# Attention pass: the row-bias arithmetic is folded into the second half's logits step on VectorE, and a larger share of the logit add goes to GpSimd

A Trainium2 kernel in raw Bass, reviewed for correctness before it was run.

## The reference

~~~python
import numpy as np
import jax
import jax.numpy as jnp
def _softmax(x, axis=-1):
    return jax.nn.softmax(x, axis=axis)
def _gelu(x):
    return jax.nn.gelu(x, approximate=True)
def _silu(x):
    return jax.nn.silu(x)
def _sigmoid(x):
    return jax.nn.sigmoid(x)
def _layernorm(x, axis=-1, eps=1e-05):
    m = jnp.mean(x, axis=axis, keepdims=True)
    v = jnp.var(x, axis=axis, keepdims=True)
    return (x - m) / jnp.sqrt(v + eps)
def _scatter_add(tgt, idx, src, axis=0):
    return tgt.at[idx].add(src)
def _segment_sum(src, seg, n):
    return jax.ops.segment_sum(src, seg, n)
kernel_name = 'mk_adj_ffn_d2_adj_r2_3308dd'
def setup_inputs(seed: int=0):
    np.random.seed(seed)
    _w = jnp.asarray
    def _rec_inputs():
        import jax
        import jax.numpy as jnp
        _gk = jax.random.key(seed)
        x = -0.0005207 + 1.001 * jax.random.normal(jax.random.fold_in(_gk, 1), (4096, 128), jnp.float32)
        _w = (1.0 + jnp.arange(4096, dtype=jnp.float32)) ** (-0.5)
        _w = _w / _w.mean()
        _pij = jnp.clip(0.000488281 * _w[:, None] * _w[None, :], 0.0, 1.0)
        _a = jax.random.uniform(jax.random.fold_in(_gk, 2), (4096, 4096)) < _pij
        adj = _a.astype(jnp.int32)
        return (x, adj)
    x, adj = _rec_inputs()
    def _L0_gnn_setup():
        import jax, jax.numpy as jnp
        import numpy as np
        N, D = (4096, 128)
        NEG_BIG = -9000000000000000.0
        key = jax.random.key(seed)
        k1, k2, k3 = jax.random.split(key, 3)
        h = jax.random.normal(k1, (N, D), dtype=jnp.float32)
        adj = jax.random.randint(k2, (N, N), 0, 2, dtype=jnp.int32)
        bound = np.sqrt(6.0 / (2 * D + 1)).astype(np.float32)
        a = jax.random.uniform(k3, (2 * D, 1), dtype=jnp.float32, minval=-bound, maxval=bound)
        return {'h': h, 'adj': adj, 'a': a}
    _L0_gnn_all = _L0_gnn_setup()
    _L0_gnn_in = {k: v for k, v in _L0_gnn_all.items() if k in ('a',)}
    del _L0_gnn_all
    def _L0_ffn_setup():
        import jax, jax.numpy as jnp
        import numpy as np
        N_EXPERTS = 8
        TOP_K = 2
        key = jax.random.key(seed)
        ks = jax.random.split(key, 5)
        B, T, C, E, H = (8, 1024, 128, 8, 341)
        scale = 1.0 / np.sqrt(C)
        return {'x': jax.random.normal(ks[0], (B, T, C), dtype=jnp.float32), 'router_w': jax.random.normal(ks[1], (E, C), dtype=jnp.float32) * scale, 'w1': jax.random.normal(ks[2], (E, H, C), dtype=jnp.float32) * scale, 'w2': jax.random.normal(ks[3], (E, C, H), dtype=jnp.float32) * (1.0 / np.sqrt(H)), 'w3': jax.random.normal(ks[4], (E, H, C), dtype=jnp.float32) * scale}
    _L0_ffn_all = _L0_ffn_setup()
    _L0_ffn_in = {k: v for k, v in _L0_ffn_all.items() if k in ('router_w', 'w1', 'w2', 'w3')}
    del _L0_ffn_all
    def _L1_gnn_setup():
        import jax, jax.numpy as jnp
        import numpy as np
        N = 4096
        IN_F = 128
        OUT_F = 128
        ALPHA = 0.2
        NEG_INF = -1000000000000.0
        def _xavier(key, shape, gain=1.414):
            fan_in, fan_out = (shape[0], shape[1])
            bound = gain * np.sqrt(6.0 / (fan_in + fan_out))
            return jax.random.uniform(key, shape, jnp.float32, -bound, bound)
        key = jax.random.key(seed)
        k1, k2, k3, k4 = jax.random.split(key, 4)
        inp = jax.random.normal(k1, (N, IN_F), jnp.float32)
        adj = jax.random.randint(k2, (N, N), 0, 2, jnp.int32)
        W = _xavier(k3, (IN_F, OUT_F))
        a = _xavier(k4, (2 * OUT_F, 1))
        return {'inp': inp, 'adj': adj, 'W': W, 'a': a}
    _L1_gnn_all = _L1_gnn_setup()
    _L1_gnn_in = {k: v for k, v in _L1_gnn_all.items() if k in ('W', 'a')}
    del _L1_gnn_all
    def _L1_ffn_setup():
        import jax, jax.numpy as jnp
        import numpy as np
        C = 128
        HID = 512
        E = 8
        TEMP = 1.0
        key = jax.random.key(seed)
        ks = jax.random.split(key, 7)
        x = jax.random.normal(ks[0], (8, 8192, C), dtype=jnp.float32)
        W1 = jax.random.normal(ks[1], (C, HID), dtype=jnp.float32) * 0.02
        b1 = jnp.zeros((HID,), dtype=jnp.float32)
        Wg = jax.random.normal(ks[2], (HID, E), dtype=jnp.float32) * 0.02
        bg = jnp.zeros((E,), dtype=jnp.float32)
        Wd = jax.random.normal(ks[3], (E, HID, C), dtype=jnp.float32) * 0.02
        bd = jnp.zeros((E, C), dtype=jnp.float32)
        return {'x': x, 'W1': W1, 'b1': b1, 'Wg': Wg, 'bg': bg, 'Wd': Wd, 'bd': bd}
    _L1_ffn_all = _L1_ffn_setup()
    _L1_ffn_in = {k: v for k, v in _L1_ffn_all.items() if k in ('W1', 'b1', 'Wg', 'bg', 'Wd', 'bd')}
    del _L1_ffn_all
    return {'x': x, 'adj': adj, 'L0_gnn_a': _L0_gnn_in['a'], 'L0_ffn_router_w': _L0_ffn_in['router_w'], 'L0_ffn_w1': _L0_ffn_in['w1'], 'L0_ffn_w2': _L0_ffn_in['w2'], 'L0_ffn_w3': _L0_ffn_in['w3'], 'L1_gnn_W': _L1_gnn_in['W'], 'L1_gnn_a': _L1_gnn_in['a'], 'L1_ffn_W1': _L1_ffn_in['W1'], 'L1_ffn_b1': _L1_ffn_in['b1'], 'L1_ffn_Wg': _L1_ffn_in['Wg'], 'L1_ffn_bg': _L1_ffn_in['bg'], 'L1_ffn_Wd': _L1_ffn_in['Wd'], 'L1_ffn_bd': _L1_ffn_in['bd']}
def reference(x, adj, L0_gnn_a, L0_ffn_router_w, L0_ffn_w1, L0_ffn_w2, L0_ffn_w3, L1_gnn_W, L1_gnn_a, L1_ffn_W1, L1_ffn_b1, L1_ffn_Wg, L1_ffn_bg, L1_ffn_Wd, L1_ffn_bd):
    import jax
    import jax.numpy as jnp
    def _L0_gnn_ref(h, adj, a):
        import jax, jax.numpy as jnp
        import numpy as np
        N, D = (4096, 128)
        NEG_BIG = -9000000000000000.0
        d = h.shape[1]
        h1 = h @ a[:d]
        h2 = h @ a[d:]
        e = jax.nn.leaky_relu(h1 + h2.T, negative_slope=0.01)
        attention = jnp.where(adj > 0, e, NEG_BIG)
        attention = jax.nn.softmax(attention, axis=1)
        return attention @ h
    def _L0_ffn_ref(x, router_w, w1, w2, w3):
        import jax, jax.numpy as jnp
        import numpy as np
        N_EXPERTS = 8
        TOP_K = 2
        B, T, C = x.shape
        flat = x.reshape(-1, C)
        logits = flat @ router_w.T
        probs = jax.nn.softmax(logits, axis=-1)
        topk_probs, topk_idx = jax.lax.top_k(probs, TOP_K)
        topk_probs = topk_probs / (jnp.sum(topk_probs, axis=-1, keepdims=True) + 1e-09)
        onehot = jax.nn.one_hot(topk_idx, N_EXPERTS, dtype=flat.dtype)
        gates = jnp.einsum('nk,nke->ne', topk_probs, onehot)
        h1 = jnp.einsum('nc,ehc->neh', flat, w1)
        h3 = jnp.einsum('nc,ehc->neh', flat, w3)
        h = jax.nn.silu(h1) * h3
        y = jnp.einsum('neh,ech->nec', h, w2)
        out = jnp.einsum('ne,nec->nc', gates, y)
        return out.reshape(B, T, C)
    def _L1_gnn_ref(inp, adj, W, a):
        import jax, jax.numpy as jnp
        import numpy as np
        N = 4096
        IN_F = 128
        OUT_F = 128
        ALPHA = 0.2
        NEG_INF = -1000000000000.0
        def _xavier(key, shape, gain=1.414):
            fan_in, fan_out = (shape[0], shape[1])
            bound = gain * np.sqrt(6.0 / (fan_in + fan_out))
            return jax.random.uniform(key, shape, jnp.float32, -bound, bound)
        h = inp @ W
        a1 = a[:OUT_F, 0]
        a2 = a[OUT_F:, 0]
        s1 = h @ a1
        s2 = h @ a2
        e = jax.nn.leaky_relu(s1[:, None] + s2[None, :], negative_slope=ALPHA)
        att = jnp.where(adj > 0, e, NEG_INF)
        att = jax.nn.softmax(att, axis=1)
        h_prime = att @ h
        return jax.nn.elu(h_prime)
    def _L1_ffn_ref(x, W1, b1, Wg, bg, Wd, bd):
        import jax, jax.numpy as jnp
        import numpy as np
        C = 128
        HID = 512
        E = 8
        TEMP = 1.0
        orig_shape = x.shape
        xf = x.reshape(-1, orig_shape[-1])
        H = jax.nn.gelu(xf @ W1 + b1, approximate=False)
        probs = jax.nn.softmax((H @ Wg + bg) / TEMP, axis=-1)
        assign = jnp.argmax(probs, axis=-1)
        out = jnp.zeros_like(xf)
        for e in range(Wd.shape[0]):
            y = H @ Wd[e] + bd[e]
            sel = (assign == e)[:, None]
            out = out + jnp.where(sel, probs[:, e:e + 1] * y, 0.0)
        return out.reshape(orig_shape)
    x = x + _L0_gnn_ref(_layernorm(x, axis=-1), adj, L0_gnn_a)
    x = x + _L0_ffn_ref(_layernorm(x, axis=-1)[None], L0_ffn_router_w, L0_ffn_w1, L0_ffn_w2, L0_ffn_w3)[0]
    x = x + _L1_gnn_ref(_layernorm(x, axis=-1), adj, L1_gnn_W, L1_gnn_a)
    x = x + _L1_ffn_ref(_layernorm(x, axis=-1)[None], L1_ffn_W1, L1_ffn_b1, L1_ffn_Wg, L1_ffn_bg, L1_ffn_Wd, L1_ffn_bd)[0]
    return x
_drawn_inputs = setup_inputs
def setup_inputs(seed=0):
    import zlib
    import numpy as np
    out = dict(_drawn_inputs(seed))
    spreads = {'L1_ffn_b1': (0.0, 0.8), 'L1_ffn_bg': (0.0, 0.673), 'L1_ffn_bd': (0.0, 0.8)}
    factors = {'L1_ffn_W1': 6.3, 'L1_ffn_Wg': 6.088, 'L1_ffn_Wd': 8.0}
    for name, (base, spread) in spreads.items():
        noise = np.random.default_rng([zlib.crc32(name.encode()), seed]).standard_normal(out[name].shape)
        drawn = base * np.exp(spread * noise) if base else spread * noise
        out[name] = jnp.asarray(drawn.astype(out[name].dtype))
    for name, factor in factors.items():
        out[name] = (out[name] * factor).astype(out[name].dtype)
    return out
~~~

## The kernel before

This version passed the check below.

Parts that the change does not touch are left out, as marked.

~~~python
from contextlib import ExitStack
import concourse.bass as bass
from concourse import mybir
F32 = mybir.dt.float32
F32R = mybir.dt.float32r
BF16 = mybir.dt.bfloat16
I32 = mybir.dt.int32
ALU = mybir.AluOpType
ACT = mybir.ActivationFunctionType
AX = mybir.AxisListType
P = 128
N = 4096
C = 128
TILES = N // P
GROUP = 4
GROUPS = TILES // GROUP
GN = GROUP * P
HALF = N // 2
EPS = 1e-5
MASKED = 2.0 ** 100
E8 = 8
HID0 = 341
ROWS0 = E8 * HID0
CH0 = -(-ROWS0 // P)
PAD0 = CH0 * P
HID1 = 512
CH1 = HID1 // P
POOL_ADDS = HALF // 2
def wait(eng, sem, value):
    if not isinstance(value, int) or value > 0:
        eng.wait_ge(sem, value)
def wait_apart(eng, sem, value, passed):
    eng.wait_ge(sem, value)
    eng.sem_inc(passed, 1)
class Chain:
    def __init__(self, eng, sem, base):
        self.eng, self.sem, self.base, self.n = eng, sem, base, 0
    def __call__(self, instruction):
        instruction.then_inc(self.sem, 1)
        self.n += 1
        self.eng.wait_ge(self.sem, self.base + self.n)
def prepare(nc, tag, passed, x_sb, ident, power, hrow, s1, s2b, a_rep, a1, w):
    with ExitStack() as ctx:
        def sem(name):
            return ctx.enter_context(nc.semaphore(tag + name))
        def buf(name, shape, dt=F32):
            return ctx.enter_context(nc.sbuf_tensor(tag + name, shape, dt))
        def psum(name, shape):
            return ctx.enter_context(nc.psum_tensor(tag + name, shape, F32))
        stats = buf("stats", [P, 2, GROUP, 6])
        mv = buf("mv", [P, 2, GROUP, 2])
        rstd = buf("rstd", [P, 2, GROUP])
        xn = buf("xn", [P, 2, GROUP, C])
        xT = buf("xT", [P, 2, GN])
        hT = buf("hT", [P, 2, GN])
        ps_t = psum("ps_t", [P, 2, GN])
        ps_s2 = psum("ps_s2", [P, 2, GN])
        ps_s1 = psum("ps_s1", [P, 2, GN])
        ps_hT = psum("ps_hT", [P, GN])
        ps_h = psum("ps_h", [P, GN])
        chain = sem("chain")
        var_ready = sem("var_ready")
        eps_added = sem("eps_added")
        rstd_ready = sem("rstd_ready")
        xn_ready = sem("xn_ready")
        turned = sem("turned")
        xT_ready = sem("xT_ready")
        hT_made = sem("hT_made")
        h_made = sem("h_made")
        hT_ready = sem("hT_ready")
        h_ready = sem("h_ready")
        s_made = sem("s_made")
        s_kept = sem("s_kept")
        block = ctx.enter_context(nc.Block())
        def tile(g, k):
            return x_sb[:, bass.ds(g * GROUP + k, 1), :].rearrange("p a c -> p (a c)")
        def groups(eng, step):
            step(0, 0)
            step(1, 1)
            with eng.Fori(1, GROUPS // 2 - 1) as j:
                step(2 * j, 0)
                step(2 * j + 1, 1)
            step(GROUPS - 2, 0)
            step(GROUPS - 1, 1)
        @block.vector
        def _(dve):
            def statistics(g, b):
                for k in range(GROUP):
                    last = nc.vector.bn_stats(stats[:, b, k, :], tile(g, k))
                last.then_inc(chain, 1)
                wait_apart(dve, chain, 2 * g + 1, passed[0])
                for k in range(GROUP):
                    last = nc.vector.bn_aggr(mv[:, b, k, :], stats[:, b, k, :])
                last.then_inc(chain, 1)
                dve.wait_ge(chain, 2 * g + 2)
                nc.vector.tensor_copy(rstd[:, b, :], mv[:, b, :, 1]).then_inc(var_ready, 1)
            def scale(g, b):
                dve.wait_ge(rstd_ready, g + 1)
                wait(dve, turned, g - 1)
                if w is None:
                    wait(dve, h_ready, g - 1)
                for k in range(GROUP):
                    last = nc.vector.tensor_scalar(xn[:, b, k, :], tile(g, k), mv[:, b, k, 0:1], rstd[:, b, k:k + 1],
                                                   ALU.subtract, ALU.mult)
                last.then_inc(xn_ready, 1)
            def keep(g, b):
                dve.wait_ge(s_made, g + 1)
                nc.vector.tensor_copy(s1[:, bass.ds(g * GROUP, GROUP)], ps_s1[:, b, 0:GROUP])
                nc.vector.tensor_copy(s2b[:, bass.ds(g * GN, GN)], ps_s2[:, b, :]).then_inc(s_kept, 1)
            def step(g, b):
                if not (isinstance(g, int) and g == GROUPS - 1):
# ... lines 112 to 122 left out
        def _(pool):
            def step(g, b):
                wait_apart(pool, var_ready, g + 1, passed[1])
                nc.gpsimd.tensor_scalar(rstd[:, b, :], rstd[:, b, :], EPS, None, ALU.add).then_inc(eps_added, 1)
                pool.wait_ge(eps_added, g + 1)
                nc.gpsimd.tensor_tensor(rstd[:, b, :], rstd[:, b, :], power[:, 0:GROUP], ALU.pow).then_inc(rstd_ready, 1)
            groups(pool, step)
        @block.scalar
        def _(act):
# ... lines 132 to 135 left out
            def step(g, b):
                rows = hrow[:, bass.ds(g * GROUP, GROUP), :]
                if w is None:
                    act.wait_ge(xn_ready, g + 1)
# ... lines 140 to 181 left out
def attend(nc, tag, passed, adj, x_sb, ident, hrow, s1, s2b, slope, elu):
    with ExitStack() as ctx:
        def sem(name):
            return ctx.enter_context(nc.semaphore(tag + name))
        def buf(name, shape, dt=F32):
            return ctx.enter_context(nc.sbuf_tensor(tag + name, shape, dt))
        adj_in = buf("adj_in", [P, 4, HALF], I32)
        mask = buf("mask", [P, 2, HALF], BF16)
        t = buf("t", [P, 2, HALF])
        r = buf("r", [P, 2, HALF])
        p = buf("p", [P, 4, HALF])
        pT = buf("pT", [P, 8, GN])
        oT = buf("oT", [P, 2, P])
        neg_s1 = buf("neg_s1", [P, TILES])
        half_max = buf("half_max", [P, 2])
        m_col = buf("m_col", [P, 3])
        bias = buf("bias", [P, 2])
        half_sum = buf("half_sum", [P, 2 * TILES])
        row_sum = buf("row_sum", [P, 1])
# ... lines 201 to 204 left out
        ps_pT = [ctx.enter_context(nc.psum_tensor(f"{tag}ps_pT{m}", [P, GN], F32)) for m in range(4)]
        ps_o = [ctx.enter_context(nc.psum_tensor(f"{tag}ps_o{m}", [P, GN], F32)) for m in range(2)]
        ps_row = [ctx.enter_context(nc.psum_tensor(f"{tag}ps_row{m}", [P, GN], F32)) for m in range(2)]
# ... lines 208 to 213 left out
        w_dve = sem("w_dve")
        bias_chain = sem("bias_chain")
        sum_chain = sem("sum_chain")
        elu_chain = sem("elu_chain")
        bias_ready = sem("bias_ready")
        p_ready = sem("p_ready")
        turned = sem("turned")
# ... lines 221 to 229 left out
        def _(sp):
            def load(i, pair, parity):
                for q in range(2):
                    k = 2 * parity + q
                    wait(sp, mask_ready, 2 * i + q - 3)
                    sp.dma_start(adj_in[:, k, :], adj[bass.ds(i * P, P), q * HALF:(q + 1) * HALF]).then_inc(adj_landed[k], 16)
            load(0, 0, 0)
            load(1, 0, 1)
# ... lines 238 to 243 left out
        def _(pool):
            def make_mask(i, pair, parity, q):
                wait(pool, t_done, 2 * i + q - 1)
                wait_apart(pool, adj_landed[2 * parity + q], 16 * pair + 16, passed[1])
                nc.gpsimd.tensor_scalar(mask[:, q, :], adj_in[:, 2 * parity + q, :], -1.0, MASKED, ALU.add,
                                        ALU.mult).then_inc(mask_ready, 1)
            def add(i, parity, q):
                h = 2 * i + q
                pool.wait_ge(r_ready, h + 1)
                slot_free(pool, h)
                nc.gpsimd.tensor_tensor(p[:, 2 * parity + q, 0:POOL_ADDS], t[:, q, 0:POOL_ADDS], r[:, q, 0:POOL_ADDS],
                                        ALU.add).then_inc(w_pool, 1)
            def step(i, pair, parity):
                for q in range(2):
                    if not (isinstance(i, int) and i == 0):
                        add(i - 1, 1 - parity, q)
                    make_mask(i, pair, parity, q)
            step(0, 0, 0)
            step(1, 0, 1)
            step(2, 1, 0)
            with pool.Fori(1, TILES // 2 - 1) as j:
                step(2 * j + 1, j, 1)
                step(2 * j + 2, j + 1, 0)
            step(TILES - 1, TILES // 2 - 1, 1)
            add(TILES - 1, 1, 0)
            add(TILES - 1, 1, 1)
        @block.scalar
        def _(act):
            def exponential(i, parity, q):
                h = 2 * i + q
                act.wait_ge(bias_ready, i + 1)
                act.wait_ge(w_pool, h + 1)
                act.wait_ge(w_dve, h + 1)
                slot = p[:, 2 * parity + q, :]
                nc.scalar.activation(slot, slot, ACT.Exp, bias=bias[:, parity:parity + 1], scale=slope,
                                     accum_out=half_sum[:, bass.ds(h, 1)]).then_inc(p_ready, 1)
            def moves(i, q):
                for m in range(4):
                    act.wait_ge(turned, 8 * i + 4 * q + m + 1)
                    wait(act, block_used, 8 * i - 8 + 4 * q + m + 1)
                    nc.scalar.copy(pT[:, 4 * q + m, :], ps_pT[m][:, :]).then_inc(moved, 1)
            def take_oT(i, parity):
                act.wait_ge(block_used, 8 * i + 8)
                wait(act, o_row, i - 1)
                nc.scalar.copy(oT[:, parity, :], ps_o[parity][:, 0:P]).then_inc(oT_ready, 1)
            def y_exponential(i, parity):
                act.wait_ge(y_ready, i + 1)
                nc.scalar.activation(y_exp[:, parity, :], y_neg[:, parity, :], ACT.Exp).then_inc(y_exped, 1)
            def step(i, parity, before=1):
                exponential(i, parity, 0)
                if before >= 1:
                    moves(i - 1, 1)
                exponential(i, parity, 1)
                moves(i, 0)
                if before >= 1:
                    take_oT(i - 1, 1 - parity)
                if elu and before >= 3:
                    y_exponential(i - 3, 1 - parity)
            for i in range(4):
                step(i, i % 2, before=i)
            with act.Fori(2, TILES // 2) as j:
                step(2 * j, 0, before=3)
                step(2 * j + 1, 1, before=3)
            moves(TILES - 1, 1)
            take_oT(TILES - 1, 1)
            if elu:
                for i in range(TILES - 3, TILES):
                    y_exponential(i, i % 2)
        @block.vector
        def _(dve):
            def logits(i, parity, q):
                h = 2 * i + q
                cols = slice(q * HALF, (q + 1) * HALF)
                wait(dve, w_pool, h - 1)
                wait_apart(dve, mask_ready, h + 1, passed[0])
                nc.vector.tensor_tensor_reduce(t[:, q, :], mask[:, q, :], s2b[:, cols], 1.0, -3.0e38,
                                               ALU.add, ALU.max, half_max[:, q:q + 1]).then_inc(t_done, 1)
                dve.wait_ge(t_done, h + 1)
                nc.vector.tensor_scalar(r[:, q, :], t[:, q, :], neg_s1[:, bass.ds(i, 1)], (1 - slope) / slope,
                                        ALU.max, ALU.mult).then_inc(r_ready, 1)
                dve.wait_ge(r_ready, h + 1)
                slot_free(dve, h)
                nc.vector.tensor_tensor(p[:, 2 * parity + q, POOL_ADDS:HALF], t[:, q, POOL_ADDS:HALF], r[:, q, POOL_ADDS:HALF],
                                        ALU.add).then_inc(w_dve, 1)
            def biases(i, parity):
                link = Chain(dve, bias_chain, 3 * i)
                one = s1[:, bass.ds(i, 1)]
                link(nc.vector.tensor_tensor(m_col[:, 0:1], half_max[:, 0:1], half_max[:, 1:2], ALU.max))
                link(nc.vector.tensor_tensor(m_col[:, 1:2], m_col[:, 0:1], one, ALU.add))
                link(nc.vector.scalar_tensor_tensor(m_col[:, 2:3], m_col[:, 1:2], slope, m_col[:, 1:2], ALU.mult, ALU.max))
                nc.vector.tensor_tensor(bias[:, parity:parity + 1], one, m_col[:, 2:3], ALU.subtract).then_inc(bias_ready, 1)
            def finish(i, parity):
                row = x_sb[:, bass.ds(i, 1), :].rearrange("p a c -> p (a c)")
                out = ps_row[parity][:, 0:C]
                dve.wait_ge(p_ready, 2 * i + 2)
                link = Chain(dve, sum_chain, 2 * i)
                link(nc.vector.tensor_tensor(row_sum[:, :], half_sum[:, bass.ds(2 * i, 1)], half_sum[:, bass.ds(2 * i + 1, 1)],
                                             ALU.add))
                link(nc.vector.reciprocal(inv_sum[:, :], row_sum[:, :]))
                dve.wait_ge(o_row, i + 1)
                if not elu:
                    nc.vector.scalar_tensor_tensor(row, out, inv_sum[:, 0:1], row, ALU.mult, ALU.add).then_inc(o_taken, 1)
                    return
                nc.vector.tensor_scalar(y[:, parity, :], out, inv_sum[:, 0:1], None, ALU.mult).then_inc(o_taken, 1)
                dve.wait_ge(o_taken, i + 1)
                nc.vector.tensor_scalar(y_neg[:, parity, :], y[:, parity, :], 0.0, None, ALU.min).then_inc(y_ready, 1)
            def finish_elu(i, parity):
                row = x_sb[:, bass.ds(i, 1), :].rearrange("p a c -> p (a c)")
                dve.wait_ge(y_exped, i + 1)
                nc.vector.scalar_tensor_tensor(y[:, parity, :], y[:, parity, :], 0.0, y_exp[:, parity, :],
                                               ALU.max, ALU.add).then_inc(elu_chain, 1)
                dve.wait_ge(elu_chain, i + 1)
                nc.vector.scalar_tensor_tensor(row, y[:, parity, :], -1.0, row, ALU.add, ALU.add)
            def step(i, parity, before=5):
                logits(i, parity, 0)
                if elu and before >= 5:
                    finish_elu(i - 5, 1 - parity)
                if before >= 3:
                    finish(i - 3, 1 - parity)
                logits(i, parity, 1)
                biases(i, parity)
            nc.vector.tensor_scalar(neg_s1[:, :], s1[:, :], -1.0, None, ALU.mult).then_inc(negated, 1)
            dve.wait_ge(negated, 1)
            for i in range(6):
                step(i, i % 2, before=i)
            with dve.Fori(3, TILES // 2) as j:
                step(2 * j, 0)
                step(2 * j + 1, 1)
            for i in range(TILES, TILES + 3):
                if elu:
                    finish_elu(i - 5, (i - 5) % 2)
                finish(i - 3, (i - 3) % 2)
            if elu:
                finish_elu(TILES - 2, 0)
                finish_elu(TILES - 1, 1)
        @block.tensor
        def _(pe):
            def turn(i, parity, q):
                h = 2 * i + q
                pe.wait_ge(p_ready, h + 1)
                for m in range(4):
                    wait(pe, moved, 4 * h - 4 + m + 1)
                    for k in range(4):
                        keys = (4 * m + k) * P
                        last = nc.tensor.transpose(ps_pT[m][:, k * P:(k + 1) * P], p[:, 2 * parity + q, keys:keys + P],
                                                   ident[:, :])
                    last.then_inc(turned, 1)
            def multiply(i, parity, q):
                h = 2 * i + q
                if q == 0:
                    wait(pe, oT_ready, i - 1)
                for m in range(4):
                    pe.wait_ge(moved, 4 * h + m + 1)
                    for k in range(4):
                        keys = 16 * q + 4 * m + k
                        last = nc.tensor.matmul(ps_o[parity][:, 0:P], hrow[:, keys, :], pT[:, 4 * q + m, k * P:(k + 1) * P],
                                                start=(keys == 0), stop=(keys == TILES - 1))
                    last.then_inc(block_used, 1)
            def back_to_rows(i, parity):
                pe.wait_ge(oT_ready, i + 1)
                wait(pe, o_taken, i - 1)
                nc.tensor.transpose(ps_row[parity][:, 0:C], oT[:, parity, :], ident[:, :]).then_inc(o_row, 1)
            def step(i, parity, first=False):
                turn(i, parity, 0)
                if not first:
                    multiply(i - 1, 1 - parity, 1)
                turn(i, parity, 1)
                multiply(i, parity, 0)
                if not first:
                    back_to_rows(i - 1, 1 - parity)
            step(0, 0, first=True)
            step(1, 1)
            with pe.Fori(1, TILES // 2) as j:
                step(2 * j, 0)
                step(2 * j + 1, 1)
            multiply(TILES - 1, 1, 1)
            back_to_rows(TILES - 1, 1)
def split_weights(nc, jobs):
    with ExitStack() as ctx:
        stages, landed = [], []
        for name, shape, dram, hi, lo in jobs:
            stages.append(ctx.enter_context(nc.sbuf_tensor(name + "_stage", shape, F32)))
            landed.append(ctx.enter_context(nc.semaphore(name + "_landed")))
        hi_ready = ctx.enter_context(nc.semaphore("split_hi_ready" + jobs[0][0]))
        lo_ready = ctx.enter_context(nc.semaphore("split_lo_ready" + jobs[0][0]))
        block = ctx.enter_context(nc.Block())
        @block.sync
        def _(sp):
            for n, (name, shape, dram, hi, lo) in enumerate(jobs):
                sp.dma_start(every(stages[n]), dram).then_inc(landed[n], 16)
        @block.scalar
        def _(act):
            for n, (name, shape, dram, hi, lo) in enumerate(jobs):
                act.wait_ge(landed[n], 16)
                nc.scalar.copy(every(hi), every(stages[n])).then_inc(hi_ready, 1)
        @block.vector
        def _(dve):
            for n, (name, shape, dram, hi, lo) in enumerate(jobs):
                if lo is not None:
                    dve.wait_ge(landed[n], 16)
                    dve.wait_ge(hi_ready, n + 1)
                    nc.vector.tensor_tensor(every(lo), every(stages[n]), every(hi).bitcast(F32), ALU.subtract).then_inc(lo_ready, 1)
def every(a):
    return a[(slice(None),) * len(a.shape)]
# ... lines 448 to 451 left out
class Normaliser:
# ... lines 453 to 469 left out
    def tile(self, g, k):
        return self.x[:, bass.ds(g * GROUP + k, 1), :].rearrange("p a c -> p (a c)")
    def statistics(self, dve, g):
        for k in range(GROUP):
            last = self.nc.vector.bn_stats(self.stats[:, k, :], self.tile(g, k))
# ... lines 475 to 481 left out
    def root(self, pool, g):
        wait_apart(pool, self.var_ready, g + 1, self.passed[1])
        self.nc.gpsimd.tensor_scalar(self.rstd[:, :], self.rstd[:, :], EPS, None, ALU.add).then_inc(self.eps_added, 1)
        pool.wait_ge(self.eps_added, g + 1)
        self.nc.gpsimd.tensor_tensor(self.rstd[:, :], self.rstd[:, :], self.power[:, 0:GROUP], ALU.pow).then_inc(self.rstd_ready, 1)
    def scale(self, dve, g):
        dve.wait_ge(self.rstd_ready, g + 1)
        wait(dve, self.turned, g)
        for k in range(GROUP):
            last = self.nc.vector.tensor_scalar(self.xn[:, k, :], self.tile(g, k), self.mv[:, k, 0:1],
                                                self.rstd[:, k:k + 1], ALU.subtract, ALU.mult)
        last.then_inc(self.xn_ready, 1)
    def turn(self, pe, g):
# ... lines 495 to 501 left out
    def take_lo(self, dve, g, b):
        dve.wait_ge(self.xT_hi_ready, g + 1)
        self.nc.vector.tensor_tensor(self.xT_lo[:, b, :], self.ps[:, :], self.xT_hi[:, b, :].bitcast(F32),
                                     ALU.subtract).then_inc(self.xT_lo_ready, 1)
class Gates:
    def __init__(self, nc, buf, sem, ident, rank, ps_misc, top, bias=None):
        self.nc, self.ident, self.rank, self.ps = nc, ident, rank, ps_misc
        self.top, self.bias = top, bias
        wide = [P, GROUP, E8]
        self.logits, self.e, self.probs = buf("logits", wide), buf("expo", wide), buf("probs", wide)
# ... lines 512 to 527 left out
        self.gT_ready = sem("gate_T_ready")
        self.links_before = 1 if bias is None else 2
        self.links_after = 10 if top == 1 else 18
    def over(self, a):
# ... lines 532 to 544 left out
    def shift(self, dve, g):
        link = Chain(dve, self.chain, (self.links_before + self.links_after) * g)
        v = self.nc.vector
        dve.wait_ge(self.logits_turned, g + 1)
        view = self.ps[:, :].rearrange("p (k c) -> p k c", k=GROUP)[:, :, 0:E8]
        if self.bias is not None:
            link(v.tensor_tensor(self.logits[:, :, :], view, self.bias[:, :, :], ALU.add))
            view = self.logits[:, :, :]
        link(v.tensor_reduce(self.m[:, :], view, AX.X, ALU.max))
        v.tensor_tensor(self.logits[:, :, :], view, self.over(self.m), ALU.subtract).then_inc(self.shifted, 1)
        assert link.n == self.links_before
    def exponential(self, act, g):
        act.wait_ge(self.shifted, g + 1)
        self.nc.scalar.activation(self.e[:, :, :], self.logits[:, :, :], ACT.Exp).then_inc(self.exped, 1)
    def choose(self, dve, g):
        link = Chain(dve, self.chain, (self.links_before + self.links_after) * g + self.links_before)
        v = self.nc.vector
        dve.wait_ge(self.exped, g + 1)
        link(v.tensor_reduce(self.s[:, :], self.e[:, :, :], AX.X, ALU.add))
        link(v.reciprocal(self.inv[:, :], self.s[:, :]))
        link(v.tensor_tensor(self.probs[:, :, :], self.e[:, :, :], self.over(self.inv), ALU.mult))
        def first_largest(src, p, oh):
            link(v.tensor_reduce(p[:, :], src[:, :, :], AX.X, ALU.max))
            link(v.tensor_tensor(self.eq[:, :, :], src[:, :, :], self.over(p), ALU.is_equal))
            link(v.tensor_tensor(self.eq[:, :, :], self.eq[:, :, :], self.rank[:, :, :], ALU.mult))
            link(v.tensor_reduce(self.km[:, :], self.eq[:, :, :], AX.X, ALU.max))
            link(v.tensor_tensor(oh[:, :, :], self.eq[:, :, :], self.over(self.km), ALU.is_equal))
        first_largest(self.probs, self.p1, self.oh)
        if self.top == 1:
            hot = v.tensor_tensor(self.gate[:, :, :], self.oh[:, :, :], self.probs[:, :, :], ALU.mult)
        else:
            link(v.scalar_tensor_tensor(self.rest[:, :, :], self.oh[:, :, :], -2.0, self.probs[:, :, :], ALU.mult, ALU.add))
            first_largest(self.rest, self.p2, self.oh2)
            v.tensor_tensor(self.oh[:, :, :], self.oh[:, :, :], self.oh2[:, :, :], ALU.add)
            link(v.scalar_tensor_tensor(self.s[:, :], self.p1[:, :], 1e-9, self.p2[:, :], ALU.add, ALU.add))
            v.tensor_tensor(self.probs[:, :, :], self.oh[:, :, :], self.probs[:, :, :], ALU.mult)
            link(v.reciprocal(self.inv[:, :], self.s[:, :]))
            hot = v.tensor_tensor(self.gate[:, :, :], self.probs[:, :, :], self.over(self.inv), ALU.mult)
        hot.then_inc(self.chain, 1)
        link.n += 1
        dve.wait_ge(self.chain, link.base + link.n)
        wait(dve, self.turned, g)
        link(v.tensor_copy(self.parts[:, :, 0:E8], self.gate[:, :, :]))
        v.tensor_tensor(self.parts[:, :, E8:2 * E8], self.gate[:, :, :], self.parts[:, :, 0:E8].bitcast(F32),
                        ALU.subtract).then_inc(self.parts_ready, 1)
        assert link.n == self.links_after, link.n
    def turn(self, pe, g):
        pe.wait_ge(self.parts_ready, g + 1)
# ... lines 593 to 599 left out
def mix_silu(nc, passed, ins, x_sb, ident, power, out):
    with ExitStack() as ctx:
        def sem(name):
            return ctx.enter_context(nc.semaphore("mix0_" + name))
        def buf(name, shape, dt=F32):
            return ctx.enter_context(nc.sbuf_tensor("mix0_" + name, shape, dt))
        def psum(name):
            return ctx.enter_context(nc.psum_tensor("mix0_" + name, [P, GN], F32))
# ... lines 608 to 657 left out
        def _(pe):
# ... lines 659 to 662 left out
            def hidden(g, b, c):
# ... lines 664 to 675 left out
                nc.tensor.matmul(ps_g[i][:, :], owner[:, units], gates.gT[:, b, :], start=True, stop=True).then_inc(h3_made, 1)
            def add(g, b, c):
                n, i = CH0 * g + c, (CH0 * b + c) % 4
                pe.wait_ge(hi_done, n + 1)
# ... lines 680 to 689 left out
            def step(g, b, first, last):
                for c in range(CH0):
                    hidden(g, b, c)
                    if c >= 2:
                        add(g, b, c - 2)
                    elif not first:
                        add(g - 1, 1 - b, CH0 - 2 + c)
                    if c == 3 and not first:
                        y_to_rows(g - 1)
# ... lines 699 to 713 left out
            groups(pe, step)
            add(GROUPS - 1, 1, CH0 - 2)
            add(GROUPS - 1, 1, CH0 - 1)
            y_to_rows(GROUPS - 1)
        @block.scalar
# ... lines 719 to 748 left out
        def _(pool):
            def step(g, b, first, last):
                for c in range(CH0):
# ... lines 752 to 754 left out
                    nc.gpsimd.tensor_tensor(ag_lo[:, i, :], ag[:, c % 2, :], ag_hi[:, i, :].bitcast(F32),
                                            ALU.subtract).then_inc(lo_done, 1)
                    if c == 6 and not last:
                        norm.root(pool, g + 1)
# ... lines 759 to 761 left out
        def _(dve):
# ... lines 763 to 766 left out
            def finish(g):
                group = x_sb[:, bass.ds(g * GROUP, GROUP), :]
                dve.wait_ge(y_turned, g + 1)
                nc.vector.tensor_tensor(group, ps_misc[:, :].rearrange("p (k c) -> p k c", k=GROUP), group,
                                        ALU.add).then_inc(y_taken, 1)
            def step(g, b, first, last):
                for c in range(CH0):
                    n, i = CH0 * g + c, c % 2
                    dve.wait_ge(silu_done, n + 1)
                    dve.wait_ge(h3_made, n + 1)
                    nc.vector.tensor_tensor(a[:, i, :], ps_h3[i][:, :], s[:, i, :], ALU.mult).then_inc(a_done, 1)
                    dve.wait_ge(a_done, n + 1)
                    wait(dve, lo_done, n - 1)
                    nc.vector.tensor_tensor(ag[:, i, :], ps_g[i][:, :], a[:, i, :], ALU.mult).then_inc(ag_done, 1)
                    if not first:
                        if c == 1:
# ... lines 783 to 810 left out
def mix_gelu(nc, passed, ins, x_sb, ident, power, out):
    with ExitStack() as ctx:
        def sem(name):
            return ctx.enter_context(nc.semaphore("mix1_" + name))
        def buf(name, shape, dt=F32):
            return ctx.enter_context(nc.sbuf_tensor("mix1_" + name, shape, dt))
        def psum(name):
            return ctx.enter_context(nc.psum_tensor("mix1_" + name, [P, GN], F32))
# ... lines 819 to 833 left out
        H = buf("H", [P, 2, GN])
# ... lines 835 to 843 left out
        norm = Normaliser(nc, passed, buf, sem, x_sb, power, ident, ps_misc)
        gates = Gates(nc, buf, sem, ident, rank, ps_misc, top=1, bias=bg)
        small_landed = sem("small_landed")
        h_made = sem("h_made")
# ... lines 848 to 870 left out
        def _(sp):
# ... lines 872 to 875 left out
            def store(g):
                sp.wait_ge(x_done, g + 1)
                sp.dma_start(rows[:, bass.ds(g * GROUP, GROUP), :], x_sb[:, bass.ds(g * GROUP, GROUP), :]).then_inc(out_stored, 16)
            with sp.Fori(0, GROUPS) as g:
                store(g)
# ... lines 881 to 951 left out
        def _(act):
            def activate(g, b, k):
                n = CH1 * g + k
                act.wait_ge(h_made, n + 1)
                wait(act, lo_done, n - 1)
                nc.scalar.activation(H[:, k % 2, :], ps_h[k % 2][:, :], ACT.Gelu, bias=b1[:, k:k + 1], scale=1.0).then_inc(gelu_done, 1)
                act.wait_ge(gelu_done, n + 1)
                nc.scalar.copy(H_hi[:, b, k, :], H[:, k % 2, :]).then_inc(hi_done, 1)
# ... lines 960 to 983 left out
        def _(pool):
            def split_lo(g, b, k):
                pool.wait_ge(hi_done, CH1 * g + k + 1)
                nc.gpsimd.tensor_tensor(H_lo[:, b, k, :], H[:, k % 2, :], H_hi[:, b, k, :].bitcast(F32),
                                        ALU.subtract).then_inc(lo_done, 1)
            def step(g, b, before, after, after2):
                for k in range(CH1):
# ... lines 991 to 1000 left out
        def _(dve):
            def finish(g):
                group = x_sb[:, bass.ds(g * GROUP, GROUP), :]
                dve.wait_ge(acc_turned, g + 1)
                nc.vector.tensor_tensor(group, ps_row[:, :].rearrange("p (k c) -> p k c", k=GROUP), group,
                                        ALU.add).then_inc(x_done, 1)
            def step(g, b, before, after, after2):
                for e in range(E8):
# ... lines 1009 to 1011 left out
                    if e == 0:
                        wait(dve, acc_turned, g)
                        nc.vector.tensor_tensor(acc[:, :], ps_y[i][:, :], spread[:, i, :], ALU.mult).then_inc(scaled_done, 1)
                        dve.wait_ge(scaled_done, n + 1)
                    else:
                        nc.vector.tensor_tensor(scaled[:, i, :], ps_y[i][:, :], spread[:, i, :], ALU.mult).then_inc(scaled_done, 1)
                        dve.wait_ge(scaled_done, n + 1)
                        wait(dve, acc_done, (E8 - 1) * g + e - 1)
                        nc.vector.tensor_tensor(acc[:, :], acc[:, :], scaled[:, i, :], ALU.add).then_inc(acc_done, 1)
                    if e == E8 - 1:
                        dve.wait_ge(acc_done, (E8 - 1) * g + e)
                        dve.wait_ge(bias_made, g + 1)
                        nc.vector.tensor_tensor(acc[:, :], ps_row[:, :], acc[:, :], ALU.add).then_inc(acc_ready, 1)
                    if e == 0 and before:
                        finish(g - 1)
# ... lines 1027 to 1049 left out
def load_constants(nc, ins, x_sb, ident, power, cols):
    with ExitStack() as ctx:
        landed = ctx.enter_context(nc.semaphore("constants_landed"))
        col_landed = ctx.enter_context(nc.semaphore("columns_landed"))
        power_filled = ctx.enter_context(nc.semaphore("power_filled"))
        filled = ctx.enter_context(nc.semaphore("columns_filled"))
# ... lines 1056 to 1072 left out
        def _(dve):
# ... lines 1074 to 1077 left out
            for layer in ("L0", "L1"):
                nc.vector.tensor_scalar(cols[layer + "rep"][:, :], cols[layer + "rep"][:, :], cols[layer + "a2"][:, 0:1],
                                        None, ALU.add).then_inc(filled, 1)
            dve.wait_ge(filled, 4)
def build(nc, ins, out):
    with ExitStack() as ctx:
        def buf(name, shape, dt=F32):
            return ctx.enter_context(nc.sbuf_tensor(name, shape, dt))
        passed = [ctx.enter_context(nc.semaphore(name)) for name in ("passed_dve", "passed_pool")]
# ... lines 1087 to 1095 left out
        for layer, slope, w in (("L0", 0.01, None), ("L1", 0.2, cols["w"])):
            with ExitStack() as inner:
                hrow = inner.enter_context(nc.sbuf_tensor(layer + "hrow", [P, TILES, C], F32))
                s1 = inner.enter_context(nc.sbuf_tensor(layer + "s1", [P, TILES], F32))
                s2b = inner.enter_context(nc.sbuf_tensor(layer + "s2b", [P, N], F32))
                prepare(nc, layer + "prep_", passed, x_sb, ident, power, hrow, s1, s2b, cols[layer + "rep"], cols[layer + "a1"], w)
                attend(nc, layer + "att_", passed, ins["adj"], x_sb, ident, hrow, s1, s2b, slope, elu=w is not None)
            mixture = mix_silu if w is None else mix_gelu
            mixture(nc, passed, ins, x_sb, ident, power, out)
def kernel(**inputs):
# ... lines 1106 to 1124 left out
    a["rank"] = np.tile(np.arange(E8, 0, -1, dtype=np.float32), (P, GROUP, 1))
    nc = bacc.Bacc("TRN2", target_bir_lowering=False, num_devices=1)
    arrays, ins = {}, {}
    for name, value in a.items():
        arrays["in_" + name] = value
        ins[name] = nc.dram_tensor("in_" + name, value.shape, mybir.dt.from_np(value.dtype), kind="ExternalInput").ap()
    out = nc.dram_tensor("out", (N, C), F32, kind="ExternalOutput").ap()
# ... lines 1132 to 1135 left out
~~~

## The change

The change shortens the path from a row block's second logits half to its exponentials. The running maximum and bias chain, formerly a separate `biases` step after the VectorE add, is interleaved with the second half's `r` computation, so the small dependent operations fill waits and `bias_ready` rises earlier. `POOL_ADDS` grows from 1024 to 1280 of 2048 columns, so GpSimd takes more of the `t + r` add and VectorE has less to do per half.

~~~diff
--- before.py
+++ after.py
@@ -24,9 +24,9 @@
 CH0 = -(-ROWS0 // P)
 PAD0 = CH0 * P
 HID1 = 512
 CH1 = HID1 // P
-POOL_ADDS = HALF // 2
+POOL_ADDS = HALF * 5 // 8
 def wait(eng, sem, value):
     if not isinstance(value, int) or value > 0:
         eng.wait_ge(sem, value)
 def wait_apart(eng, sem, value, passed):
@@ -317,22 +317,25 @@
                 wait(dve, w_pool, h - 1)
                 wait_apart(dve, mask_ready, h + 1, passed[0])
                 nc.vector.tensor_tensor_reduce(t[:, q, :], mask[:, q, :], s2b[:, cols], 1.0, -3.0e38,
                                                ALU.add, ALU.max, half_max[:, q:q + 1]).then_inc(t_done, 1)
+                link = Chain(dve, bias_chain, 3 * i)
+                one = s1[:, bass.ds(i, 1)]
                 dve.wait_ge(t_done, h + 1)
+                if q == 1:
+                    nc.vector.tensor_tensor(m_col[:, 0:1], half_max[:, 0:1], half_max[:, 1:2], ALU.max).then_inc(bias_chain, 1)
                 nc.vector.tensor_scalar(r[:, q, :], t[:, q, :], neg_s1[:, bass.ds(i, 1)], (1 - slope) / slope,
                                         ALU.max, ALU.mult).then_inc(r_ready, 1)
+                if q == 1:
+                    dve.wait_ge(bias_chain, 3 * i + 1)
+                    link.n = 1
+                    link(nc.vector.tensor_tensor(m_col[:, 1:2], m_col[:, 0:1], one, ALU.add))
+                    link(nc.vector.scalar_tensor_tensor(m_col[:, 2:3], m_col[:, 1:2], slope, m_col[:, 1:2], ALU.mult, ALU.max))
+                    nc.vector.tensor_tensor(bias[:, parity:parity + 1], one, m_col[:, 2:3], ALU.subtract).then_inc(bias_ready, 1)
                 dve.wait_ge(r_ready, h + 1)
                 slot_free(dve, h)
                 nc.vector.tensor_tensor(p[:, 2 * parity + q, POOL_ADDS:HALF], t[:, q, POOL_ADDS:HALF], r[:, q, POOL_ADDS:HALF],
                                         ALU.add).then_inc(w_dve, 1)
-            def biases(i, parity):
-                link = Chain(dve, bias_chain, 3 * i)
-                one = s1[:, bass.ds(i, 1)]
-                link(nc.vector.tensor_tensor(m_col[:, 0:1], half_max[:, 0:1], half_max[:, 1:2], ALU.max))
-                link(nc.vector.tensor_tensor(m_col[:, 1:2], m_col[:, 0:1], one, ALU.add))
-                link(nc.vector.scalar_tensor_tensor(m_col[:, 2:3], m_col[:, 1:2], slope, m_col[:, 1:2], ALU.mult, ALU.max))
-                nc.vector.tensor_tensor(bias[:, parity:parity + 1], one, m_col[:, 2:3], ALU.subtract).then_inc(bias_ready, 1)
             def finish(i, parity):
                 row = x_sb[:, bass.ds(i, 1), :].rearrange("p a c -> p (a c)")
                 out = ps_row[parity][:, 0:C]
                 dve.wait_ge(p_ready, 2 * i + 2)
@@ -360,9 +363,8 @@
                     finish_elu(i - 5, 1 - parity)
                 if before >= 3:
                     finish(i - 3, 1 - parity)
                 logits(i, parity, 1)
-                biases(i, parity)
             nc.vector.tensor_scalar(neg_s1[:, :], s1[:, :], -1.0, None, ALU.mult).then_inc(negated, 1)
             dve.wait_ge(negated, 1)
             for i in range(6):
                 step(i, i % 2, before=i)
~~~

## The check

The check is the build for the chip, then a run in the instruction-level simulator with its race detector on. The run must end, and the outputs must be finite and agree with the reference within bounds. The ways it can end:

A. it passes
B. a data race: two accesses to the same memory (SBUF, PSUM or DRAM) that nothing orders, a PSUM bank conflict among them
C. a semaphore race: a wait that different increments can meet, or an increment or clear that is not ordered with a wait and can change what the wait sees
D. deadlock or hang: instructions wait on each other for ever, whether the build finds the cycle, the simulator stops, or the run times out
E. NaN or inf turns up in an output or on the way
F. wrong values: finite, but they differ from the reference by more than the check allows
G. a read of memory that was never written or still holds another tile's data, or an access out of bounds
H. the build refuses the kernel: no space, an operand or instruction that the hardware rules do not allow, or a check of the builder such as low-precision accumulation
I. the chip stops the program with an error

## The review, before the run

**The split of the add.** `POOL_ADDS` is now 1280. GpSimd writes `p[..., 0:1280]` and VectorE writes `p[..., 1280:2048]`, so the ranges are disjoint and cover the half. ScalarE waits on both `w_pool` and `w_dve` at `h + 1`. Rewriting `t` and `r` is still guarded by `wait(dve, w_pool, h - 1)`, and `mask` by `t_done`. Safe.

**Counts on `bias_chain`.** Each trip adds three: the max with its explicit `then_inc`, then two `link` calls. With `link.n = 1` set by hand, the waits are 3i+1, 3i+2 and 3i+3. The `Chain` built for q = 0 emits nothing. `bias_ready` still rises once per trip. Safe.

**`half_max` and `m_col`.** Both halves of `half_max` are complete at `dve.wait_ge(t_done, h + 1)` with h = 2i+1. The max is waited for before the next trip rewrites `half_max`. The `m_col` columns are chained as before. The `r` operation still follows the `t_done` wait. Safe.

**Deadlock.** The moved code waits only on increments VectorE has already issued, so no new cross-engine edge or cycle arises. No shape, dtype or space changes matter.

**`bias`, two columns used again every second trip.** VectorE writes `bias[:, parity:parity + 1]` in trip i. ScalarE reads that column in `exponential(i, parity, 0)` and `exponential(i, parity, 1)`. Trip i may overwrite it only after `exponential(i-2, parity, 1)`, which raises `p_ready` to 2i-2.

Previously `biases` came after `slot_free(dve, 2i+1)`. That helper's body is not shown. Four `p` slots and four `turned` increments per half imply a wait of 4h-12. For h = 2i+1 this covers half 2(i-2)+1, whose `turn` had waited for `p_ready` at 2i-2. The wait that freed the `p` slot therefore also freed the bias column.

The write now precedes that wait. Only `slot_free(dve, 2i)` lies before it, which proves half 0 of trip i-2 and not half 1.

For i >= 3 another path remains. `finish(i - 3, ...)` runs between the two halves and waits `dve.wait_ge(o_row, i + 1)` with its own argument i-3, that is `o_row` >= i-2. TensorE issues that `back_to_rows(i-3)` in its step i-2, after `turn(i-2, parity, 1)`, which waits for `p_ready` >= 2i-2. These trips are ordered, including every trip of the `Fori`.

For i = 2, `if before >= 3` skips `finish`. With real numbers, the waits ahead of the bias write are:
- `slot_free(dve, 4)`: `turned` >= 4, which needs only `p_ready` >= 1, hence `exponential(0, 0, 0)`;
- `w_pool` >= 4 and `mask_ready` >= 6, whose GpSimd and DMA chains contain no ScalarE event, since `slot_free(pool, 3)` gives zero;
- `t_done` >= 6 and `bias_chain` 7, 8 and 9, all VectorE's own.

Nothing requires `p_ready` >= 2. The write of `bias[:, 0:1]` for i = 2 is unordered with the read in `exponential(0, 0, 1)`. The wait that would order them, `slot_free(dve, 5)` with `turned` >= 8, comes just after. The Trainium skill's architecture overview says engines run in parallel and synchronise only through semaphores, so program order in VectorE's stream gives ScalarE no protection. Both layers have this opening trip.

**Numerics.** In ordinary timing ScalarE probably reads the old bias several microseconds before the overwrite, so values would likely agree. A detector that follows ordering would report the pair. One that credits every increment already seen when a wait passes could miss it, because `turned` may already be 8 by then.

Least trusted place: the `bias` subtract in `logits` at i = 2, q = 1, now ahead of `slot_free(dve, h)`.

Chances: A 0.20, B 0.73, C 0.02, D 0.01, E 0.01, F 0.01, G 0.005, H 0.01, I 0.005.

Forecast: B

## The result

The version failed with a data race.

~~~text
RaceCondition: Single-core race (core 0)
WRITE(L0att_bias) without proper synchronization with prior op READ(L0att_bias) which is Activation instruction #18, but this WRITE is only synchronized with Activation instructions through #17.
Prior Instruction I-788 : ACT Activation wait:S[L0att_w_dve]>=2 out=[dt.float32@L0att_p_set+2048:[[8192, 128], [1, 2048]], dt.float32@L0att_half_sum_set+1:[[64, 128], [1, 1]]] in=[dt.float32@L0att_p_set+2048:[[8192, 128], [1, 2048]], dt.float32@L0att_bias_set:[[2, 128], [1, 1]], 0.01, 0] func=ActivationFunctionType.Exp  update:S[L0att_p_ready]++1
Current Instruction I-1161 : DVE TensorTensor wait:S[L0att_bias_chain]>=9 out=[dt.float32@L0att_bias_set:[[2, 128], [1, 1]]] in=[dt.float32@L0s1_set+2:[[32, 128], [1, 1]], dt.float32@L0att_m_col_set+2:[[3, 128], [1, 1]]] op=AluOpType.subtract  update:S[L0att_bias_ready]++1
~~~

## The repair

A later version passed the same check. Against the failing version:

~~~diff
--- before.py
+++ after.py
@@ -324,18 +324,19 @@
                 if q == 1:
                     nc.vector.tensor_tensor(m_col[:, 0:1], half_max[:, 0:1], half_max[:, 1:2], ALU.max).then_inc(bias_chain, 1)
                 nc.vector.tensor_scalar(r[:, q, :], t[:, q, :], neg_s1[:, bass.ds(i, 1)], (1 - slope) / slope,
                                         ALU.max, ALU.mult).then_inc(r_ready, 1)
                 if q == 1:
                     dve.wait_ge(bias_chain, 3 * i + 1)
                     link.n = 1
                     link(nc.vector.tensor_tensor(m_col[:, 1:2], m_col[:, 0:1], one, ALU.add))
                     link(nc.vector.scalar_tensor_tensor(m_col[:, 2:3], m_col[:, 1:2], slope, m_col[:, 1:2], ALU.mult, ALU.max))
+                    wait(dve, p_ready, 2 * i - 2)
                     nc.vector.tensor_tensor(bias[:, parity:parity + 1], one, m_col[:, 2:3], ALU.subtract).then_inc(bias_ready, 1)
                 dve.wait_ge(r_ready, h + 1)
                 slot_free(dve, h)
                 nc.vector.tensor_tensor(p[:, 2 * parity + q, POOL_ADDS:HALF], t[:, q, POOL_ADDS:HALF], r[:, q, POOL_ADDS:HALF],
                                         ALU.add).then_inc(w_dve, 1)
             def finish(i, parity):
                 row = x_sb[:, bass.ds(i, 1), :].rearrange("p a c -> p (a c)")
                 out = ps_row[parity][:, 0:C]
                 dve.wait_ge(p_ready, 2 * i + 2)
~~~

## Why

**Which trips the message names.** The read is I-788, an Exp on ScalarE. It waits for `S[L0att_w_dve]>=2` and writes `L0att_p_set+2048` and `L0att_half_sum_set+1`. In `exponential`, `w_dve` is waited for at h + 1, `half_sum` is indexed by h, and slot 1 of `p` is parity 0, q = 1. So h = 1: this is `exponential(0, 0, 1)`, which reads bias column 0.

The write is I-1161, the subtract on VectorE. It waits for `S[L0att_bias_chain]>=9` and reads `L0s1_set+2`. The second `link` of a trip waits at 3i + 3, so i = 2. With parity 0 it writes the same column.

**What orders the two.** `bias` has two columns, so trip 2 reuses trip 0's column. The reuse is safe only after `exponential(0, 0, 1)` has raised `p_ready` to 2.

Before the change, `biases(i, parity)` ran after `logits(i, parity, 1)` and so after `slot_free(dve, h)` with h = 5. The helper's body is not printed. It guards p slot 1, which half 1 used before. With four slots and four `turned` increments per half, the wait should be `turned` >= 8. `turn(0, 0, 1)` reaches that count only after `pe.wait_ge(p_ready, h + 1)` with value 2. The wait for the `p` slot thus also covered the bias column.

The change puts the subtract ahead of that line. The last `slot_free` that VectorE has then passed is `slot_free(dve, 4)`, by the same count `turned` >= 4, which needs `p_ready` >= 1. That covers `exponential(0, 0, 0)`. ScalarE issues the two exponentials of trip 0 back to back. This fits the message: ordered "through #17", while the read is "#18". The other waits before the write, on `w_pool`, `mask_ready`, `t_done`, `r_ready` and `bias_chain`, carry no ScalarE completion for half 1.

**Why trip 2.** Trips 0 and 1 are the first uses of the two columns. From trip 3 on, `finish(i - 3, 1 - parity)` runs between the halves and waits for `o_row` >= i - 2. TensorE raises that after `turn(i - 2, parity, 1)`, which waited for `p_ready` >= 2i - 2. Trip 2 has neither protection, because `if before >= 3:` skips `finish`. This is by reading; the tool names only the one pair.

**The repair.** One line, `wait(dve, p_ready, 2 * i - 2)`, stands directly before the subtract. ScalarE increments `p_ready` once per half, and the last reader of the column is half 2(i - 2) + 1. The count after it is 2i - 2, which is 2 for i = 2. For i = 0 and 1 the helper `wait` emits nothing.

This is a cure. It makes VectorE wait for the very read that the write must follow, and it adds no cycle: at i = 2, `exponential(0, 0, 1)` needs `bias_ready` and `w_dve` counts that VectorE has already issued and a `w_pool` count that VectorE has already waited for, and from trip 3 on the `o_row` wait in `finish` already implies the same `p_ready` count. From trip 3 on it looks redundant by the count above; a version that waits only at trip 2 was not run.

The rest of the change has no part in the fault. `POOL_ADDS = HALF * 5 // 8`, `link.n = 1` and the moved maximum all remain in the version that passed.

**Not settled.** The body of `slot_free` is inferred. The run stopped in L0, so the same pair in L1 is expected from the shared code but not shown.

## On a chip

The missing order is real on a chip, since the Trainium skill's architecture overview says engines run in parallel and synchronise only through semaphores: if ScalarE ran late, the second half of row tile 0 would be exponentiated with tile 2's bias and give wrong weights. In ordinary timing harm looks unlikely, because after `slot_free(dve, 4)` VectorE still has the add of half 4 and two full passes of half 5 before the write, while ScalarE may start the read at once. This rests on that page and the code; no chip run is shown.

## The review in hindsight

The review was right, down to the instruction pair. The deciding step was asking what the old position of `biases` had been giving for free: "The wait that freed the `p` slot therefore also freed the bias column." It then asked what still ordered the write once the subtract stood before `slot_free(dve, h)`.

It did not stop at the steady state, where `finish` supplies another path through `o_row`. It went to the unrolled opening trips, saw that `if before >= 3` drops that path, and listed the waits ahead of the write at i = 2 with numbers, though it left out VectorE's own `r_ready`. The predicted bound, `p_ready` >= 1 where 2 is needed, agrees with "through #17" against "#18". The form of `slot_free` was marked as inferred, and the message fits the inference.

## What to carry to other kernels

When an instruction is moved up past a wait, list every buffer it writes and ask which of them that wait was protecting, even if the wait is named for another buffer. Count the last reader's semaphore value for each reused slot and look for a wait on that value, or one that implies it, before the write. Do the count for the unrolled first trips as well as the loop body: a step that start-up conditions skip may be the only thing that orders the reuse.
